# A change to a kernel

A Trainium2 kernel in Tile. Each change is traced through the code before it is run; then its result is given, and at the end why.

## The inputs

From the reference program:

~~~python
kernel_name = 'mk_hybrid_d2_jaxref_r8_bc2f41'
~~~

The reference program's inputs, by name, type and shape:

~~~text
L0_attn_a_x: float32 [4, 512, 128]
L0_attn_a_Wq: float32 [128, 128]
L0_attn_a_Wk: float32 [128, 128]
L0_attn_a_Wv: float32 [128, 128]
L0_attn_a_Wo: float32 [128, 128]
L0_attn_b_Wq: float32 [128, 128]
L0_attn_b_Wk: float32 [128, 128]
L0_attn_b_Wv: float32 [128, 128]
L0_attn_b_Wo: float32 [128, 128]
L0_attn_b_bo: float32 [128]
L0_attn_b_proj: float32 [16, 32, 8]
L0_ffn_gate_w: float32 [8, 128]
L0_ffn_w1: float32 [8, 128, 128]
L0_ffn_b1: float32 [8, 128]
L0_ffn_w2: float32 [8, 128, 128]
L0_ffn_b2: float32 [8, 128]
L0_ffn_w3: float32 [8, 128, 128]
L0_ffn_b3: float32 [8, 128]
L0_ffn_sw1: float32 [256, 128]
L0_ffn_sw2: float32 [256, 128]
L0_ffn_sw3: float32 [128, 256]
L1_attn_a_Wq: float32 [128, 512]
L1_attn_a_Wk: float32 [128, 512]
L1_attn_a_Wv: float32 [128, 512]
L1_attn_a_Wa: float32 [128, 512]
L1_attn_a_ba: float32 [512]
L1_attn_a_Wo: float32 [512, 128]
L1_attn_a_gamma: float32 [128]
L1_attn_a_beta: float32 [128]
L1_attn_b_wq: float32 [128, 128]
L1_attn_b_wk: float32 [128, 128]
L1_attn_b_wv: float32 [128, 128]
L1_attn_b_wo: float32 [128, 128]
L1_attn_b_gn_w: float32 [128]
L1_attn_b_gn_b: float32 [128]
L1_ffn_w_gate: float32 [352, 128]
L1_ffn_w_up: float32 [352, 128]
L1_ffn_w_down: float32 [128, 352]
~~~

## The kernel

This version passes the check below. Parts that the changes do not touch are left out, as marked.

~~~python
from contextlib import ExitStack, contextmanager
import numpy as np
import concourse.bass as bass
import concourse.tile as tile
from concourse import mybir
F32 = mybir.dt.float32
BF16 = mybir.dt.np(mybir.dt.bfloat16)
U32 = mybir.dt.uint32
AF = mybir.ActivationFunctionType
ALU = mybir.AluOpType
AX = mybir.AxisListType
P = 128
B, T = 4, 512
NT = B * T // P
J = T // P
H, DH = 16, 8
NG, HG = 4, 4
M = 32
E = 8
NH, DI = 8, 64
FF, NF, BLK = 352, 3, 16
def _constants():
# ... lines 23 to 33 left out
    c["first"] = np.tile(np.arange(E, 0, -1, dtype=f), (P, 1))
    c["two"] = (r[:, None] // DI == np.arange(2)[None, :]).astype(f)
    lev = np.zeros((P, 6, 64), f)
    for l in range(6):
        right = r[(r >> l) & 1 == 1]
        lev[:, l, :] = ((r[:, None] >> (l + 1)) == (right[None, :] >> (l + 1))) & ((r[:, None] >> l) & 1 == 0)
    c["lev"] = lev.reshape(P, -1)
    lo, hi = f(np.log(1.0 - 0.999)), f(np.log(1.0 - 0.9))
    gam = (f(1.0) - np.exp(np.linspace(lo, hi, H, dtype=f)).astype(f)).astype(np.float64)
    dist = r[None, :] - r[:, None]
    dec = np.where(dist[:, None, :] >= 0, gam[None, :, None] ** np.maximum(dist, 0)[:, None, :], 0.0)
# ... lines 45 to 55 left out
def _heads32(w):
    out = np.zeros(w.shape[:-1] + (H, 32), w.dtype)
    out[..., :DH] = w.reshape(w.shape[:-1] + (H, DH))
    return out.reshape(w.shape[:-1] + (H * 32,))
def _rows32(w):
    t = _heads32(w.T).T.reshape(NG, P, w.shape[1])
    return t.transpose(1, 0, 2).reshape(P, -1)
def _chunks(w):
    return w.reshape(-1, P, w.shape[1]).transpose(1, 0, 2).reshape(P, -1)
def _pad_rows(w, n):
    out = np.zeros((n, w.shape[1]), w.dtype)
    out[:w.shape[0]] = w
    return out
def _arrange(**a):
# ... lines 70 to 78 left out
    o["bo"] = np.tile(a["L0_attn_b_bo"], J)[None, :]
# ... lines 80 to 93 left out
    return {k: np.ascontiguousarray(v) for k, v in o.items()}
def _bc(ap, n):
    return ap.unsqueeze(len(ap.shape)).to_broadcast(list(ap.shape) + [n])
def _over(ap, n):
    return ap.unsqueeze(1).to_broadcast([ap.shape[0], n] + list(ap.shape[1:]))
class Net:
    def __init__(self, ctx, tc, d):
        self.tc, self.nc, self.d = tc, tc.nc, d
        nc = self.nc
        self.acts = ctx.enter_context(tc.tile_pool(name="acts", bufs=1))
        self.stat = ctx.enter_context(tc.tile_pool(name="stat", bufs=2))
        self.psum = None
        self.X = self.acts.tile([P, NT, P], F32, tag="X", name="X")
# ... lines 107 to 112 left out
        self.eps = self.acts.tile([P, 1], F32, tag="eps", name="eps")
        nc.vector.memset(self.eps, 1e-5)
        self.ones = self.acts.tile([1, P], F32, tag="ones", name="ones")
        nc.vector.memset(self.ones, 1.0)
        self.ident = self.k["ident"]
        self.quantized = None
    @contextmanager
    def banks(self, single, pairs):
        pool = lambda name, bufs: self.tc.tile_pool(name=name, bufs=bufs, space=bass.MemoryType.PSUM)
        with ExitStack() as ctx:
            self.psum = ctx.enter_context(pool("psum", single))
            self.pairs = ctx.enter_context(pool("pairs", pairs)) if pairs else None
            yield
    def load(self, pool, names):
        for name in names:
            src = self.d[name]
            self.k[name] = pool.tile(list(src.shape), src.dtype, tag=name, name=self.nm(name))
            self.nc.sync.dma_start(self.k[name], src)
    def nm(self, s):
        self.n += 1
        return f"{s}_{self.n}"
    def bank(self, shape=(P, T)):
        return self.psum.tile(list(shape), F32, tag="bank", name=self.nm("bank"))
    def new(self, pool, shape, tag, **kw):
        return pool.tile(list(shape), F32, tag=tag, name=self.nm(tag), **kw)
    def xb(self, b):
        return self.X[:, b * J:(b + 1) * J, :]
    def rstd(self, var, tag):
        nc = self.nc
        r = self.new(self.stat, var.shape, tag)
        nc.scalar.activation(r, var, AF.Sqrt, bias=self.eps)
        nc.vector.reciprocal(r, r)
        return r
    def norm(self, src):
        nc = self.nc
        mv = self.new(self.stat, [P, NT, 2], "mv")
        for i in range(NT):
            st = self.new(self.stat, [P, 6], "bn", bufs=4)
            nc.vector.bn_stats(st, src(i))
            nc.vector.bn_aggr(mv[:, i, :], st)
        r = self.rstd(mv[:, :, 1], "rstd")
        def make(pool, b, tag):
            xn = self.new(pool, [P, J, P], tag)
            for j in range(J):
                i = b * J + j
                nc.vector.tensor_scalar(xn[:, j, :], src(i), mv[:, i, 0:1], r[:, i:i + 1], ALU.subtract, ALU.mult)
            return xn
        return make
    def transposed(self, pool, xn, tag, scale=None, bias=None):
        nc = self.nc
        out = self.new(pool, [P, T], tag)
        ps = self.bank()
        for j in range(J):
            nc.tensor.transpose(ps[:, j * P:(j + 1) * P], xn[:, j, :], self.ident)
        if scale is None:
            nc.scalar.copy(out, ps)
        else:
            nc.scalar.activation(out, ps, AF.Identity, scale=scale, bias=bias)
        return out
    def xi(self, i):
        return self.X[:, i, :]
    def mm(self, out, lhsT, rhs, start=True, stop=True):
        self.nc.tensor.matmul(out, lhsT=lhsT, rhs=rhs, start=start, stop=stop)
    def add_x(self, b, ps):
        self.nc.vector.tensor_tensor(self.xb(b), self.xb(b), ps.rearrange("p (j d) -> p j d", d=P), ALU.add)
    def attention(self):
        nc, k = self.nc, self.k
        wa = k["wa"]
        wq, wk, wv, wo = (wa[:, i * P:(i + 1) * P] for i in range(4))
        scale = float(np.float32(1.0) / np.sqrt(np.float32(DH)))
        by_query = (((0, 0), (1, P)), ((2, 0),), ((3, 0),))
        by_key = (((0, 0),), ((1, 0), (3, 3 * P)), ((2, 0),))
        ALL = range(HG)
        with ExitStack() as ctx:
            tp = lambda name, bufs: ctx.enter_context(self.tc.tile_pool(name="a_" + name, bufs=bufs))
            big, mid, pt = tp("big", 1), tp("mid", 2), tp("pt", 3)
            pair = lambda: self.pairs.tile([P, 2, T], F32, tag="pair", name=self.nm("pair"))
# ... lines 190 to 200 left out
            ots = {}
            def prepare(b):
                xs = self.transposed(mid, norm(mid, b, "xn"), "xnT")
                for w, pads, t in ((wq, qs, "qc"), (wk, ks, "kc")):
                    ps = self.bank()
                    self.mm(ps, w, xs)
                    c = self.new(mid, [P, T], t)
                    nc.scalar.copy(c, ps)
                    for h in range(H):
                        nc.sync.dma_start(pads[b % 2][32 * (h % HG):32 * (h % HG) + DH, h // HG, :], c[h * DH:(h + 1) * DH, :])
                ps = self.bank()
                for j in range(J):
                    self.mm(ps[:, j * P:(j + 1) * P], xs[:, j * P:(j + 1) * P], wv)
                nc.scalar.copy(vs[b % 2][:, :, :, :DH], ps.rearrange("p (j h d) -> p j h d", j=J, d=DH))
                ots[b] = self.new(mid, [P, NG, T], "ot")
# ... lines 216 to 232 left out
            def shifted(g):
                b, G = divmod(g, NG)
                ps = self.bank()
                for c in range(J):
                    nc.tensor.transpose(ps[:, c * P:(c + 1) * P], tops[g % 2][:, c, :], self.ident)
                qm = self.new(mid, [P, T], "qm")
                nc.vector.tensor_tensor(qm, qs[b % 2][:, G, :], ps, ALU.subtract)
                return qm
            def weigh(g, qm, step):
# ... lines 242 to 251 left out
                for h in range(2):
                    w = pt.tile([P, 2, T], F32, tag=f"w{h}", name=self.nm(f"w{h}"))
# ... lines 254 to 259 left out
                return ws
            def values(g, po, ws, step):
                b, G = divmod(g, NG)
                for c, o in step:
                    for i in ALL:
                        r = slice(32 * i, 32 * i + 32)
                        self.mm(po[r, c * P:], vs[b % 2][:, c, 4 * G + i, :], ws[i // 2][:, i % 2, o:o + T - c * P],
                                start=(c == 0), stop=(step is by_key[-1]))
            def project(b):
                ot = ots.pop(b)
                mg = self.new(mid, [P, J, P], "mg")
                for half in range(2):
                    ps = pair()
                    for jj in range(2):
                        j = 2 * half + jj
                        for G in range(NG):
                            nc.tensor.transpose(ps[:, jj, G * P:(G + 1) * P], ot[:, G, j * P:(j + 1) * P], self.ident)
                    num = ps.rearrange("p j (h r) -> p j h r", r=32)
                    den = self.new(mid, [P, 2, H], "den")
                    nc.vector.tensor_scalar(den, num[:, :, :, DH], 1e-12, None, ALU.max)
                    nc.vector.reciprocal(den, den)
                    nc.vector.tensor_tensor(mg[:, 2 * half:2 * half + 2, :].rearrange("p j (h d) -> p j h d", d=DH),
                                            num[:, :, :, :DH], _bc(den, DH), ALU.mult)
                mT = self.transposed(mid, mg, "mT")
                ps = self.bank()
                for j in range(J):
                    self.mm(ps[:, j * P:(j + 1) * P], mT[:, j * P:(j + 1) * P], wo)
                self.add_x(b, ps)
# ... lines 288 to 314 left out
    def experts(self):
        nc, k = self.nc, self.k
        we, ws = k["we"], k["ws"]
# ... lines 318 to 320 left out
        with ExitStack() as ctx:
            tp = lambda name, bufs: ctx.enter_context(self.tc.tile_pool(name="e_" + name, bufs=bufs))
# ... lines 323 to 342 left out
            def pick(out, x):
                red(m, x, ALU.max)
                tt(out, x, _bc(m, E), ALU.is_equal)
                tt(out, out, first, ALU.mult)
                red(m, out, ALU.max)
                tt(out, out, _bc(m, E), ALU.is_equal)
# ... lines 349 to 356 left out
            for b in range(B):
# ... lines 358 to 378 left out
                waiting = []
                def into_y(src, rhs, begin=False, end=False):
                    for j in range(J):
                        self.mm(py[:, j * P:(j + 1) * P], src[:, j * P:(j + 1) * P], rhs,
                                start=(begin and j == 0), stop=(end and j == J - 1))
                def second(e, h, x3):
                    ps = self.bank()
                    self.mm(ps, w2[:, e * P:(e + 1) * P], h)
                    y = self.new(sm, [P, T], "y")
                    nc.vector.scalar_tensor_tensor(y, ps, b2[:, e:e + 1], x3, ALU.add, ALU.mult)
                    waiting.append((y, self.ident))
                ahead = None
                begun = False
                for e in range(E):
# ... lines 393 to 404 left out
                    if len(waiting) > 1:
                        into_y(*waiting.pop(0), begin=not begun)
                        begun = True
                second(*ahead)
                for c in range(2):
# ... lines 410 to 415 left out
                    nc.vector.tensor_tensor(y, h, p2, ALU.mult)
                    into_y(*waiting.pop(0))
                    waiting.append((y, sw3[:, c * P:(c + 1) * P]))
                while waiting:
                    into_y(*waiting.pop(0), end=not waiting)
                self.add_x(b, py)
    def favor(self):
        nc, k = self.nc, self.k
        wb = k["wb"]
        wq, wk, wv, wo = (wb[:, i * P:(i + 1) * P] for i in range(4))
        pb = wb[:, 4 * P:]
        A = DH + 1
        scale, rm, eps = 1.0 / float(np.sqrt(DH)), 1.0 / float(np.sqrt(M)), 1e-6
        with ExitStack() as ctx:
            tp = lambda name, bufs: ctx.enter_context(self.tc.tile_pool(name="f_" + name, bufs=bufs))
            mid, sm = tp("mid", 2), tp("sm", 3)
            norm = self.norm(self.xi)
            def features(xs, w, tag):
                ps = self.bank()
                self.mm(ps, w, xs)
# ... lines 436 to 454 left out
            for b in range(B):
# ... lines 456 to 465 left out
                W = HG * A
# ... lines 467 to 500 left out
    def gated(self):
        nc, k = self.nc, self.k
        wg = k["wg"]
        wq, wk, wv, wa, wo = (wg[:, i * T:(i + 1) * T] for i in range(5))
        gs = k["gs"]
        lev = k["lev"].bitcast(U32)
        with ExitStack() as ctx:
            tp = lambda name, bufs: ctx.enter_context(self.tc.tile_pool(name="g_" + name, bufs=bufs))
            big, mid, qf, sm = tp("big", 1), tp("mid", 2), tp("qf", 6), tp("sm", 4)
            norm = self.norm(self.xi)
            res = [norm(big, b, f"res{b}") for b in range(B)]
            norm = self.norm(lambda i: res[i // J][:, i % J, :])
            def prepare(b):
                xs = self.transposed(mid, norm(mid, b, "xn"), "xnT", scale=gs[:, NG:NG + 1], bias=gs[:, NG + 1:NG + 2])
                pairs = []
                pd = self.bank([P, J * NG * 4])
                dd = pd.rearrange("p (j q x) -> p j q x", q=NG, x=4)
                for p in range(NG):
                    c = slice(p * P, (p + 1) * P)
                    pq, pk, pa = self.bank(), self.bank(), self.bank()
                    self.mm(pa, wa[:, c], xs)
                    self.mm(pk, wk[:, c], xs)
                    self.mm(pq, wq[:, c], xs)
                    Q, K, A = (self.new(qf, [P, T], n) for n in ("Q", "K", "A"))
                    nc.scalar.activation(A, pa, AF.Sigmoid, bias=gs[:, p:p + 1])
                    nc.scalar.copy(K, pk)
                    kk, qk = self.new(mid, [P, T], "kk"), self.new(mid, [P, T], "qk")
                    nc.scalar.activation(kk, pk, AF.Square)
                    nc.vector.tensor_tensor(qk, pq, K, ALU.mult)
                    nc.vector.tensor_tensor(Q, pq, A, ALU.mult)
                    for j in range(J):
                        t = slice(j * P, (j + 1) * P)
                        self.mm(dd[:, j, p, 0:2], qk[:, t], k["two"])
                        self.mm(dd[:, j, p, 2:4], kk[:, t], k["two"])
                    pairs.append((Q, K, A))
                dg = self.new(mid, [P, J, NG, 2], "dg")
                nc.scalar.copy(dg, dd[:, :, :, 0:2])
                rn = self.new(mid, [P, J, NG, 2], "rn")
                nc.vector.tensor_scalar(rn, dd[:, :, :, 2:4], 1e-24, None, ALU.max)
                nc.scalar.activation(rn, rn, AF.Sqrt)
                nc.vector.reciprocal(rn, rn)
                V = self.new(mid, [P, J, T], "V")
                for j in range(J):
                    ps = self.bank()
                    self.mm(ps, xs[:, j * P:(j + 1) * P], wv)
                    nc.vector.tensor_tensor(V[:, j, :].rearrange("p (h d) -> p h d", d=DI),
                                            ps.rearrange("p (h d) -> p h d", d=DI),
                                            _bc(rn[:, j].rearrange("p q x -> p (q x)"), DI), ALU.mult)
                return pairs, dg, V
            def halves(t, l):
                v = t.rearrange("p (n two w) -> p n two w", two=2, w=1 << l)
                return v[:, :, 0, :], v[:, :, 1, :]
            def attend(b, two, pairs, dg, V, ot):
                heads = [(p, hh) for p in two for hh in range(2)]
                rows = [slice(0, DI), slice(DI, P)]
                W, tot, banks = {}, {}, {}
                for p, hh in heads:
                    w = self.new(sm, [P, J, P], "w", bufs=8)
                    nc.gpsimd.tensor_tensor(w, _over(self.ident, J), _bc(dg[:, :, p, hh], P), ALU.mult)
                    W[p, hh] = [w]
                for p in two:
                    tot[p] = pairs[p][2]
                for l in range(9):
                    for p in two:
                        Q, K, _ = pairs[p]
                        for hh in range(2):
                            r = rows[hh]
                            w = W[p, hh][0]
                            if l < 6:
                                if l % 2 == 0:
                                    banks[p, hh] = self.bank([P, 2, J, 64])
                                ps = banks[p, hh]
                                for c in range(J):
                                    t = slice(c * P, (c + 1) * P)
                                    self.mm(ps[:, l % 2, c, :], K[r, t], halves(Q[r, t], l)[1])
                                out = halves(w.rearrange("p c t -> p (c t)"), l)[1]
                                nb, wd = P >> (l + 1), 1 << l
                                mask = _over(lev[:, l * 64:(l + 1) * 64], J)
                                nc.vector.copy_predicated(
                                    w.rearrange("p c (n two w) -> p c n two w", two=2, w=wd)[:, :, :, 1, :],
                                    mask.rearrange("p c (n w) -> p c n w", w=wd),
                                    ps[:, l % 2].rearrange("p c (n w) -> p c n w", w=wd))
                            elif l == 6:
                                ps = self.bank([DI, J, DI])
                                for c in range(J):
                                    self.mm(ps[:, c, :], K[r, c * P:c * P + DI], Q[r, c * P + DI:(c + 1) * P])
                                nc.scalar.copy(w[:DI, :, DI:], ps)
                            else:
                                n = P if l == 7 else 2 * P
                                ps = self.bank([P, 2, n])
                                for i in range(2):
                                    ks, qs = (2 * i * P, (2 * i + 1) * P) if l == 7 else (i * P, 2 * P)
                                    self.mm(ps[:, i, :], K[r, ks:ks + P], Q[r, qs:qs + n])
                                o = self.new(sm, [P, 2, n], f"w{l}")
                                nc.scalar.copy(o, ps)
                                W[p, hh].append(o)
                        if l < 8:
                            n, wd = T >> (l + 1), 1 << l
                            tl, tr = halves(tot[p], 0)
                            tl, tr = tl.rearrange("p n w -> p (n w)"), tr.rearrange("p n w -> p (n w)")
                            qr, kl = halves(Q, l)[1], halves(K, l)[0]
                            nc.vector.tensor_tensor(qr, qr, _bc(tl, wd), ALU.mult)
                            nc.gpsimd.tensor_tensor(kl, kl, _bc(tr, wd), ALU.mult)
                            if l < 7:
                                t = self.new(sm, [P, n], f"t{l}", bufs=2)
                                nc.gpsimd.tensor_tensor(t, tl, tr, ALU.mult)
                                tot[p] = t
                for p in two:
                    po = self.bank()
                    for hh in range(2):
                        w, w7, w8 = W[p, hh]
                        h = 2 * p + hh
                        v = lambda c: V[:, c, h * DI:(h + 1) * DI]
                        o = po[rows[hh], :]
                        for c in range(J):
                            self.mm(o[:, c * P:(c + 1) * P], v(c), w[:, c, :], start=(c == 0), stop=False)
                        for i in range(2):
                            self.mm(o[:, (2 * i + 1) * P:(2 * i + 2) * P], v(2 * i), w7[:, i, :], start=False, stop=False)
                        for i in range(2):
                            self.mm(o[:, 2 * P:], v(i), w8[:, i, :], start=False, stop=(i == 1))
                    nc.scalar.copy(ot[:, p, :], po)
            ready = prepare(0)
            for b in range(B):
                nc.gpsimd.tensor_tensor(self.xb(b), self.xb(b), res[b], ALU.add)
                ot = self.new(big, [P, NG, T], "ot")
                attend(b, (0, 1), *ready, ot)
                attend(b, (2, 3), *ready, ot)
                ready = prepare(b + 1) if b + 1 < B else None
                ps = self.bank()
                for j in range(J):
                    for p in range(NG):
                        self.mm(ps[:, j * P:(j + 1) * P], ot[:, p, j * P:(j + 1) * P], wo[:, p * P:(p + 1) * P],
                                start=(p == 0), stop=(p == NG - 1))
                self.add_x(b, ps)
    def fp4(self, pool, dst, src):
        nc = self.nc
        n = src.shape[1]
        nb = n // BLK
        blk = lambda t: t.rearrange("p (n k) -> p n k", k=BLK)
        ts, stt = nc.vector.tensor_scalar, nc.vector.scalar_tensor_tensor
        sc, rc = self.new(pool, [P, nb], f"sc{n}"), self.new(pool, [P, nb], f"rc{n}")
        nc.vector.tensor_reduce(sc, blk(src), AX.X, ALU.max, apply_absolute_value=True)
        ts(sc, sc, 1.0 / 6.0, 1e-12, ALU.mult, ALU.max)
        nc.vector.reciprocal(rc, sc)
        ts(sc, sc, 0.5, None, ALU.mult)
        z, a, s, u = (self.new(pool, [P, n], f"{t}{n}") for t in "zasu")
        nc.gpsimd.tensor_tensor(blk(z), blk(src), _bc(rc, BLK), ALU.mult)
        nc.scalar.activation(a, z, AF.Abs)
        ts(s, a, 0.25, None, ALU.is_gt)
        ts(u, a, 5.0, 2.0, ALU.is_gt, ALU.mult)
        stt(s, a, 0.75, s, ALU.is_gt, ALU.add)
        stt(u, a, 3.5, u, ALU.is_gt, ALU.add)
        stt(s, a, 1.25, s, ALU.is_gt, ALU.add)
        stt(u, a, 2.5, u, ALU.is_gt, ALU.add)
        stt(s, a, 1.75, s, ALU.is_gt, ALU.add)
        stt(s, u, 2.0, s, ALU.mult, ALU.add)
        stt(s.bitcast(U32), z.bitcast(U32), 0x80000000, s.bitcast(U32), ALU.bitwise_and, ALU.bitwise_or)
        nc.gpsimd.tensor_tensor(blk(dst), blk(s), _bc(sc, BLK), ALU.mult)
    def quantized_weights(self):
# ... lines 660 to 662 left out
        wT = self.acts.tile([P, 2 * FF], F32, tag="fwT", name="fwT")
        dT = self.acts.tile([P, NF * P], F32, tag="fdT", name="fdT")
        with self.tc.tile_pool(name="qw", bufs=1) as pool:
# ... lines 666 to 684 left out
    def fp4_ffn(self):
        nc = self.nc
        wT, dT = self.quantized_weights()
        with ExitStack() as ctx:
            tp = lambda name, bufs: ctx.enter_context(self.tc.tile_pool(name="q_" + name, bufs=bufs))
# ... lines 690 to 733 left out
    def retention(self):
        nc, k = self.nc, self.k
        wr = k["wr"]
        wq, wk = wr[:, :P], wr[:, P:2 * P]
        o = 2 * P
        wqp, wkp, wvp, wo = (wr[:, o + i * T:o + (i + 1) * T] for i in range(4))
        gw, gb = (wr[:, o + 4 * T + i * NG:o + 4 * T + (i + 1) * NG] for i in range(2))
        dec = k["dec"].rearrange("p (h t) -> p h t", t=P)
        with ExitStack() as ctx:
            tp = lambda name, bufs: ctx.enter_context(self.tc.tile_pool(name="r_" + name, bufs=bufs))
# ... lines 744 to 746 left out
            def states(b):
                xnT[b] = xs = self.transposed(mid, norm(mid, b, "xn"), "xnT")
                ps = self.bank()
                self.mm(ps, wq, xs)
                qd = self.new(mid, [P, T], "qd")
                nc.vector.tensor_tensor(qd, ps, k["qdec"], ALU.mult)
                v = self.new(mid, [P, J, T], "v")
                pk = self.bank([P, J, P])
                for j in range(J):
                    t = slice(j * P, (j + 1) * P)
                    self.mm(pk[:, j, :], xs[:, t], wk)
                    ps = self.bank()
                    self.mm(ps, xs[:, t], wvp)
                    nc.scalar.copy(v[:, j, :], ps)
                kd = self.new(mid, [P, J, P], "kd")
                nc.vector.tensor_tensor(kd, pk, _over(k["kdec"], J), ALU.mult)
                S = [None]
                for c in range(J - 1):
                    ps = self.bank()
                    self.mm(ps, kd[:, c, :], v[:, c, :])
                    s = self.new(mid, [P, T], f"S{c}")
                    nc.vector.tensor_tensor(s, ps, k["same"], ALU.mult)
                    if c:
                        nc.vector.scalar_tensor_tensor(s, S[c], k["cdec"], s, ALU.mult, ALU.add)
                    S.append(s)
                return qd, v, S
            def weigh(b, G):
# ... lines 774 to 789 left out
                return ws
            def values(G, ws, qd, v, S, y):
                po = self.bank()
                for c in range(J):
                    t = slice(c * P, (c + 1) * P)
                    if c:
                        self.mm(po[:, t], S[c][:, G * P:(G + 1) * P], qd[:, t], stop=False)
                    for i in range(HG):
                        h = 4 * G + i
                        self.mm(po[32 * i:32 * i + 32, t], v[:, c, 32 * h:32 * h + 32], ws[i][:, c, :], start=(c == 0))
                nc.scalar.copy(y[:, G, :], po)
# ... lines 801 to 843 left out
    def store(self, out):
        ov = out.rearrange("(n p) d -> p n d", p=P)
        for b in range(B):
            self.nc.sync.dma_start(ov[:, b * J:(b + 1) * J, :], self.xb(b))
LAYERS = (
    (("attention", "experts", "favor", "experts"),
     ("wa", "kone", "identb", "lateb", "ws", "first", "we", "b3", "wb", "mhalf", "own", "bo")),
    (("gated", "fp4_ffn", "retention", "fp4_ffn"),
     ("gs", "wg", "two", "lev", "wf", "wr", "qdec", "kdec", "same", "cdec", "dec", "avg")),
)
BANKS = {"attention": (2, 3)}
def program(tc, d, out, layers=LAYERS):
    with ExitStack() as ctx:
        net = Net(ctx, tc, d)
        for i, (stages, names) in enumerate(layers):
            with tc.tile_pool(name=f"layer{i}", bufs=1, reuse_waits="tile") as pool:
                net.load(pool, names)
                for s in stages:
                    with net.banks(*BANKS.get(s, (8, 0))):
                        getattr(net, s)()
        net.store(out)
def kernel(**inputs):
# ... lines 866 to 869 left out
    for name, a in {**_arrange(**inputs), **_constants()}.items():
        arrays[f"in_{name}_dram"] = a
        d[name] = nc.dram_tensor(f"in_{name}_dram", a.shape, mybir.dt.from_np(a.dtype), kind="ExternalInput").ap()
    out = nc.dram_tensor("out_0_dram", (B * T, P), F32, kind="ExternalOutput").ap()
# ... lines 874 to 878 left out
~~~

## The check

Each version is built for the chip and then run in the instruction-level simulator with its race detector on. The run must end, and the outputs must be finite and agree with the reference within bounds. A version can fail by a data race, a semaphore race, a deadlock, NaN or inf, wrong values, a read of memory that it has not written, or a refusal by the build. The simulator fills memory that was never written with NaN and refuses most reads of bytes that still belong to an earlier tile. Tile gives a tile its slot at its first write; tiles of one tag take their slots in the order in which the code first writes them, while other ready work may be reordered; a deadlock over slots is found when the kernel is built. The race detector takes semaphore waits and drains, with what follows from them, as order. Queue order serves between TensorE's matmuls and transposes, except in the row-tile case below; on another engine it does not order a compute instruction's write after an earlier compute instruction's read, whatever the distance. It also counts as data races, when nothing orders them, two engines on one PSUM bank and 32-partition quadrant, reads included; two matmuls from different row tiles of one tiling mode into one bank and quadrant; and two Pool instructions in which different Q7 cores both read or both write the same 16 partitions, the cores being counted from each operand's start partition. A wait on an engine's compute instruction covers its earlier compute instructions. Most reads of SBUF or PSUM bytes last written under another tensor's name are refused, padding included.

## Change 1, to the kernel above

~~~diff
--- before.py
+++ after.py
@@ -38,6 +38,7 @@
         right = r[(r >> l) & 1 == 1]
         lev[:, l, :] = ((r[:, None] >> (l + 1)) == (right[None, :] >> (l + 1))) & ((r[:, None] >> l) & 1 == 0)
     c["lev"] = lev.reshape(P, -1)
+    c["tri"] = r[:, None] <= r[None, :]
     lo, hi = f(np.log(1.0 - 0.999)), f(np.log(1.0 - 0.9))
     gam = (f(1.0) - np.exp(np.linspace(lo, hi, H, dtype=f)).astype(f)).astype(np.float64)
     dist = r[None, :] - r[:, None]
@@ -114,6 +115,8 @@
         nc.vector.memset(self.eps, 1e-5)
         self.ones = self.acts.tile([1, P], F32, tag="ones", name="ones")
         nc.vector.memset(self.ones, 1.0)
+        self.onesp = self.acts.tile([P, 1], F32, tag="onesp", name="onesp")
+        nc.vector.memset(self.onesp, 1.0)
         self.ident = self.k["ident"]
         self.quantized = None
     @contextmanager
@@ -500,138 +503,301 @@
                 self.add_x(b, ps)
     def gated(self):
         nc, k = self.nc, self.k
-        wg = k["wg"]
+        wg, gs = k["wg"], k["gs"]
         wq, wk, wv, wa, wo = (wg[:, i * T:(i + 1) * T] for i in range(5))
+        tri = k["tri"].bitcast(U32)
+        tt = nc.vector.tensor_tensor
+        rows = [slice(0, DI), slice(DI, P)]
+        chunks = [slice(c * P, (c + 1) * P) for c in range(J)]
+        with ExitStack() as ctx:
+            tp = lambda c, name, bufs: c.enter_context(self.tc.tile_pool(name="g_" + name, bufs=bufs))
+            big = tp(ctx, "big", 1)
+            before = ctx.enter_context(ExitStack())
+            mid = tp(before, "mid", 2)
+            mv = self.new(big, [P, NT, 2], "mv")
+            for i in range(NT):
+                st = self.new(self.stat, [P, 6], "bn", bufs=4)
+                nc.vector.bn_stats(st, self.xi(i))
+                nc.vector.bn_aggr(mv[:, i, :], st)
+            r1 = self.rstd(mv[:, :, 1], "rstd")
+            r2 = self.new(big, [P, NT], "r2")
+            tt(r2, mv[:, :, 1], r1, ALU.mult)
+            tt(r2, r2, r1, ALU.mult)
+            r2 = self.rstd(r2, "rstd2")
+            tt(r2, r2, r1, ALU.mult)
+            nba = self.new(big, [P, NG], "nba")
+            nc.vector.tensor_scalar(nba, gs[:, :NG], -1.0, None, ALU.mult)
+            run = self.new(big, [P, J, P], "run")
+            nc.gpsimd.memset(run, 1.0)
+            nc.gpsimd.memset(run[:, :, 0:1], 0.0)
+            run = run.rearrange("p c t -> p (c t)")
+            same = self.new(big, [P, P], "same")
+            nc.gpsimd.memset(same, 0.0)
+            for r in rows:
+                nc.gpsimd.memset(same[r, r], 1.0)
+            edge = self.new(big, [P, B, 2, NG, J], "edge")
+            rn = self.new(big, [P, B, J, NG, 2], "rn")
+            xs, D, KD = [], [], []
+            def scaled(pool, b, tag, r):
+                xn = self.new(pool, [P, J, P], tag)
+                for j in range(J):
+                    i = b * J + j
+                    nc.vector.tensor_scalar(xn[:, j, :], self.xi(i), mv[:, i, 0:1], r[:, i:i + 1], ALU.subtract, ALU.mult)
+                return xn
+            def gates(b):
+                xs.append(self.new(big, [P, T], f"xs{b}"))
+                ps = self.bank()
+                xn = scaled(mid, b, "xn", r2)
+                for j in range(J):
+                    nc.tensor.transpose(ps[:, chunks[j]], xn[:, j, :], self.ident)
+                nc.scalar.activation(xs[b], ps, AF.Identity, scale=gs[:, NG:NG + 1], bias=gs[:, NG + 1:NG + 2])
+                D.append(self.new(big, [P, NG, T], f"D{b}"))
+                C = D[b]
+                at = lambda t, i: t.rearrange("p g (c t) -> p g c t", t=P)[:, :, :, i]
+                for p in range(NG):
+                    ps = self.bank()
+                    self.mm(ps, wa[:, p * P:(p + 1) * P], xs[b])
+                    nc.scalar.activation(C[:, p, :], ps, AF.Exp, scale=-1.0, bias=nba[:, p:p + 1])
+                ed = self.new(mid, [P, NG, T], "ed")
+                for h in range(2):
+                    two = slice(2 * h, 2 * h + 2)
+                    nc.scalar.activation(C[:, two, :], C[:, two, :], AF.Ln, bias=1.0)
+                    for p in (2 * h, 2 * h + 1):
+                        nc.vector.tensor_tensor_scan(C[:, p, :], run, C[:, p, :], 0.0, ALU.mult, ALU.add)
+                    nc.gpsimd.tensor_copy(edge[:, b, 0, two], at(C[:, two, :], P // 2 - 1))
+                    for p in (2 * h, 2 * h + 1):
+                        c = C[:, p, :].rearrange("p (c t) -> p c t", t=P)
+                        nc.gpsimd.tensor_tensor(c, c, _bc(edge[:, b, 0, p], P), ALU.subtract)
+                    nc.scalar.activation(ed[:, two, :], D[b][:, two, :], AF.Exp)
+                nc.gpsimd.tensor_copy(edge[:, b, 1], at(D[b], P - 1))
+                return ed
+            def keys(b, ed):
+                KD.append(self.new(big, [P, NG, T], f"KD{b}"))
+                pd = self.bank([P, J, NG, 2])
+                for p in range(NG):
+                    ps = self.bank()
+                    self.mm(ps, wk[:, p * P:(p + 1) * P], xs[b])
+                    kk = self.new(mid, [P, T], "kk")
+                    nc.scalar.activation(kk, ps, AF.Square)
+                    tt(KD[b][:, p, :], ps, ed[:, p, :], ALU.mult)
+                    for j in range(J):
+                        self.mm(pd[:, j, p, :], kk[:, chunks[j]], k["two"])
+                nc.vector.tensor_scalar(rn[:, b], pd, 1e-24, None, ALU.max)
+            with self.tc.manual_schedule(engines={mybir.EngineType.PE}):
+                eds = {0: gates(0), 1: gates(1)}
+                keys(0, eds.pop(0))
+                eds[2] = gates(2)
+                keys(1, eds.pop(1))
+                eds[3] = gates(3)
+                keys(2, eds.pop(2))
+                ok = self.new(big, [P, B * 2 * NG * J], "ok")
+                nc.vector.tensor_scalar(ok, edge.rearrange("p b e g c -> p (b e g c)"), 30.0, None, ALU.is_le)
+                one = self.new(big, [P, 1], "one")
+                nc.vector.tensor_reduce(one, ok, AX.X, ALU.min)
+                ps = self.bank([1, 1])
+                self.mm(ps, one, self.onesp)
+                flag = big.tile([1, 1], mybir.dt.int32, tag="flag", name=self.nm("flag"))
+                nc.vector.tensor_scalar(flag, ps, P - 0.5, None, ALU.is_ge)
+                keys(3, eds.pop(3))
+                nc.scalar.activation(rn, rn, AF.Sqrt)
+                nc.vector.reciprocal(rn, rn)
+            def by_token(pool, b, j, V):
+                ps = self.bank()
+                self.mm(ps, xs[b][:, chunks[j]], wv)
+                tt(V[:, j, :].rearrange("p (h d) -> p h d", d=DI), ps.rearrange("p (h d) -> p h d", d=DI),
+                   _bc(rn[:, b, j].rearrange("p q x -> p (q x)"), DI), ALU.mult)
+            def project(b, pool, ot):
+                res = scaled(pool, b, "res", r1)
+                nc.gpsimd.tensor_tensor(self.xb(b), self.xb(b), res, ALU.add)
+                ps = self.bank()
+                for j in range(J):
+                    for p in range(NG):
+                        self.mm(ps[:, chunks[j]], ot[:, p, chunks[j]], wo[:, p * P:(p + 1) * P],
+                                start=(p == 0), stop=(p == NG - 1))
+                self.add_x(b, ps)
+            before.close()
+            fine = nc.values_load(flag, min_val=0, max_val=1)
+            with self.tc.If(fine > 0) as choice:
+                with ExitStack() as arm:
+                    self.chunked(arm, tp, D, KD, edge, same, tri, wq, xs, by_token, project)
+            with choice.Else():
+                with ExitStack() as arm:
+                    self.closed(arm, tp, wq, wk, wa, xs, by_token, project)
+    def chunked(self, arm, tp, D, KD, edge, same, tri, wq, xs, by_token, project):
+        nc = self.nc
+        tt = nc.vector.tensor_tensor
+        rows = [slice(0, DI), slice(DI, P)]
+        chunks = [slice(c * P, (c + 1) * P) for c in range(J)]
+        once, two = tp(arm, "once", 1), tp(arm, "two", 2)
+        ws = [self.new(once, [P, 2, T], f"w{i}") for i in range(3)]
+        for w in ws:
+            nc.gpsimd.memset(w, 0.0)
+        done = 0
+        def prepare(b, st):
+            st.update(Q=self.new(two, [P, NG, T], "Q"), V=self.new(two, [P, J, T], "V"), R=[None],
+                      K=self.new(once, [P, NG, J - 1, P], "kt"))
+            f = self.new(two, [P, J - 1, NG], "f")
+            def queries(p):
+                if p == 0:
+                    for h in range(2):
+                        nc.scalar.activation(D[b][:, 2 * h:2 * h + 2, :], D[b][:, 2 * h:2 * h + 2, :], AF.Exp, scale=-1.0)
+                    nc.gpsimd.tensor_tensor(f.rearrange("p c g -> p g c"), edge[:, b, 0, :, 1:], edge[:, b, 1, :, :J - 1], ALU.add)
+                    nc.scalar.activation(f, f, AF.Exp, scale=-1.0)
+                ps = self.bank()
+                self.mm(ps, wq[:, p * P:(p + 1) * P], xs[b])
+                tt(st["Q"][:, p, :], ps, D[b][:, p, :], ALU.mult)
+            def keys(p):
+                ps = self.bank([P, J - 1, P])
+                for c in range(J - 1):
+                    nc.tensor.transpose(ps[:, c, :], KD[b][:, p, chunks[c]], self.ident)
+                nc.scalar.copy(st["K"][:, p], ps)
+            def states(c):
+                fm = self.new(two, [P, NG, P], "fm")
+                nc.gpsimd.tensor_tensor(fm, _over(same, NG), _bc(f[:, c, :], P), ALU.mult)
+                ps = self.bank([P, NG, P])
+                for p in range(NG):
+                    self.mm(ps[:, p, :], st["K"][:, p, c, :], st["V"][:, c, p * P:(p + 1) * P])
+                r = self.new(two, [P, NG, P], f"R{c}")
+                if c:
+                    tt(r, ps, st["R"][c], ALU.add)
+                    tt(r, r, fm, ALU.mult)
+                else:
+                    tt(r, ps, fm, ALU.mult)
+                st["R"].append(r)
+            order = [lambda p=p: queries(p) for p in range(NG)]
+            order += [lambda j=j: by_token(two, b, j, st["V"]) for j in range(J)]
+            order += [lambda p=p: keys(p) for p in range(NG)]
+            order += [lambda c=c: states(c) for c in range(J - 1)]
+            return order
+        def scores(b, st, p):
+            nonlocal done
+            ps = self.pairs.tile([P, 2, J, P], F32, tag="pair", name=self.nm("pair"))
+            for c in range(J):
+                for hh in range(2):
+                    self.mm(ps[:, hh, c, :], KD[b][rows[hh], p, chunks[c]], st["Q"][rows[hh], p, chunks[c]])
+            w = ws[done % 3]
+            done += 1
+            flat = lambda t: t.rearrange("p h (c t) -> p (h c) t", t=P)
+            nc.vector.copy_predicated(flat(w), _over(tri, 2 * J), ps.rearrange("p h c t -> p (h c) t"))
+            return w
+        def values(b, st, p, w, ot):
+            po = self.bank()
+            for c in range(1, J):
+                self.mm(po[:, chunks[c]], st["R"][c][:, p, :], st["Q"][:, p, chunks[c]], start=(c == 1), stop=False)
+            for c in range(J):
+                for hh in range(2):
+                    h = 2 * p + hh
+                    self.mm(po[rows[hh], chunks[c]], st["V"][:, c, h * DI:(h + 1) * DI], w[:, hh, chunks[c]], start=False, stop=(c == J - 1))
+            nc.scalar.copy(ot[:, p, :], po)
+        with self.tc.manual_schedule(engines={mybir.EngineType.PE}):
+            st = {}
+            for piece in prepare(0, st):
+                piece()
+            for b in range(B):
+                ot = self.new(once, [P, NG, T], "ot")
+                after = {}
+                todo = prepare(b + 1, after) if b + 1 < B else []
+                ahead = None
+                for p in range(NG):
+                    now = scores(b, st, p)
+                    for piece in todo[4 * p:4 * p + 4]:
+                        piece()
+                    if ahead is not None:
+                        values(b, st, p - 1, ahead, ot)
+                    ahead = now
+                values(b, st, NG - 1, ahead, ot)
+                project(b, two, ot)
+                st = after
+    def closed(self, arm, tp, wq, wk, wa, xs, by_token, project):
+        nc, k = self.nc, self.k
         gs = k["gs"]
         lev = k["lev"].bitcast(U32)
-        with ExitStack() as ctx:
-            tp = lambda name, bufs: ctx.enter_context(self.tc.tile_pool(name="g_" + name, bufs=bufs))
-            big, mid, qf, sm = tp("big", 1), tp("mid", 2), tp("qf", 6), tp("sm", 4)
-            norm = self.norm(self.xi)
-            res = [norm(big, b, f"res{b}") for b in range(B)]
-            norm = self.norm(lambda i: res[i // J][:, i % J, :])
-            def prepare(b):
-                xs = self.transposed(mid, norm(mid, b, "xn"), "xnT", scale=gs[:, NG:NG + 1], bias=gs[:, NG + 1:NG + 2])
-                pairs = []
-                pd = self.bank([P, J * NG * 4])
-                dd = pd.rearrange("p (j q x) -> p j q x", q=NG, x=4)
-                for p in range(NG):
-                    c = slice(p * P, (p + 1) * P)
-                    pq, pk, pa = self.bank(), self.bank(), self.bank()
-                    self.mm(pa, wa[:, c], xs)
-                    self.mm(pk, wk[:, c], xs)
-                    self.mm(pq, wq[:, c], xs)
-                    Q, K, A = (self.new(qf, [P, T], n) for n in ("Q", "K", "A"))
-                    nc.scalar.activation(A, pa, AF.Sigmoid, bias=gs[:, p:p + 1])
-                    nc.scalar.copy(K, pk)
-                    kk, qk = self.new(mid, [P, T], "kk"), self.new(mid, [P, T], "qk")
-                    nc.scalar.activation(kk, pk, AF.Square)
-                    nc.vector.tensor_tensor(qk, pq, K, ALU.mult)
-                    nc.vector.tensor_tensor(Q, pq, A, ALU.mult)
-                    for j in range(J):
-                        t = slice(j * P, (j + 1) * P)
-                        self.mm(dd[:, j, p, 0:2], qk[:, t], k["two"])
-                        self.mm(dd[:, j, p, 2:4], kk[:, t], k["two"])
-                    pairs.append((Q, K, A))
-                dg = self.new(mid, [P, J, NG, 2], "dg")
-                nc.scalar.copy(dg, dd[:, :, :, 0:2])
-                rn = self.new(mid, [P, J, NG, 2], "rn")
-                nc.vector.tensor_scalar(rn, dd[:, :, :, 2:4], 1e-24, None, ALU.max)
-                nc.scalar.activation(rn, rn, AF.Sqrt)
-                nc.vector.reciprocal(rn, rn)
-                V = self.new(mid, [P, J, T], "V")
-                for j in range(J):
-                    ps = self.bank()
-                    self.mm(ps, xs[:, j * P:(j + 1) * P], wv)
-                    nc.vector.tensor_tensor(V[:, j, :].rearrange("p (h d) -> p h d", d=DI),
-                                            ps.rearrange("p (h d) -> p h d", d=DI),
-                                            _bc(rn[:, j].rearrange("p q x -> p (q x)"), DI), ALU.mult)
-                return pairs, dg, V
-            def halves(t, l):
-                v = t.rearrange("p (n two w) -> p n two w", two=2, w=1 << l)
-                return v[:, :, 0, :], v[:, :, 1, :]
-            def attend(b, two, pairs, dg, V, ot):
-                heads = [(p, hh) for p in two for hh in range(2)]
-                rows = [slice(0, DI), slice(DI, P)]
-                W, tot, banks = {}, {}, {}
-                for p, hh in heads:
-                    w = self.new(sm, [P, J, P], "w", bufs=8)
-                    nc.gpsimd.tensor_tensor(w, _over(self.ident, J), _bc(dg[:, :, p, hh], P), ALU.mult)
-                    W[p, hh] = [w]
-                for p in two:
-                    tot[p] = pairs[p][2]
-                for l in range(9):
-                    for p in two:
-                        Q, K, _ = pairs[p]
-                        for hh in range(2):
-                            r = rows[hh]
-                            w = W[p, hh][0]
-                            if l < 6:
-                                if l % 2 == 0:
-                                    banks[p, hh] = self.bank([P, 2, J, 64])
-                                ps = banks[p, hh]
-                                for c in range(J):
-                                    t = slice(c * P, (c + 1) * P)
-                                    self.mm(ps[:, l % 2, c, :], K[r, t], halves(Q[r, t], l)[1])
-                                out = halves(w.rearrange("p c t -> p (c t)"), l)[1]
-                                nb, wd = P >> (l + 1), 1 << l
-                                mask = _over(lev[:, l * 64:(l + 1) * 64], J)
-                                nc.vector.copy_predicated(
-                                    w.rearrange("p c (n two w) -> p c n two w", two=2, w=wd)[:, :, :, 1, :],
-                                    mask.rearrange("p c (n w) -> p c n w", w=wd),
-                                    ps[:, l % 2].rearrange("p c (n w) -> p c n w", w=wd))
-                            elif l == 6:
-                                ps = self.bank([DI, J, DI])
-                                for c in range(J):
-                                    self.mm(ps[:, c, :], K[r, c * P:c * P + DI], Q[r, c * P + DI:(c + 1) * P])
-                                nc.scalar.copy(w[:DI, :, DI:], ps)
-                            else:
-                                n = P if l == 7 else 2 * P
-                                ps = self.bank([P, 2, n])
-                                for i in range(2):
-                                    ks, qs = (2 * i * P, (2 * i + 1) * P) if l == 7 else (i * P, 2 * P)
-                                    self.mm(ps[:, i, :], K[r, ks:ks + P], Q[r, qs:qs + n])
-                                o = self.new(sm, [P, 2, n], f"w{l}")
-                                nc.scalar.copy(o, ps)
-                                W[p, hh].append(o)
-                        if l < 8:
-                            n, wd = T >> (l + 1), 1 << l
-                            tl, tr = halves(tot[p], 0)
-                            tl, tr = tl.rearrange("p n w -> p (n w)"), tr.rearrange("p n w -> p (n w)")
-                            qr, kl = halves(Q, l)[1], halves(K, l)[0]
-                            nc.vector.tensor_tensor(qr, qr, _bc(tl, wd), ALU.mult)
-                            nc.gpsimd.tensor_tensor(kl, kl, _bc(tr, wd), ALU.mult)
-                            if l < 7:
-                                t = self.new(sm, [P, n], f"t{l}", bufs=2)
-                                nc.gpsimd.tensor_tensor(t, tl, tr, ALU.mult)
-                                tot[p] = t
-                for p in two:
-                    po = self.bank()
-                    for hh in range(2):
-                        w, w7, w8 = W[p, hh]
-                        h = 2 * p + hh
-                        v = lambda c: V[:, c, h * DI:(h + 1) * DI]
-                        o = po[rows[hh], :]
+        rows = [slice(0, DI), slice(DI, P)]
+        sm = tp(arm, "closed", 1)
+        def halves(t, l):
+            v = t.rearrange("p (n two w) -> p n two w", two=2, w=1 << l)
+            return v[:, :, 0, :], v[:, :, 1, :]
+        def attend(b, p, V, ot):
+            c = slice(p * P, (p + 1) * P)
+            pq, pk, pa = self.bank(), self.bank(), self.bank()
+            self.mm(pa, wa[:, c], xs[b])
+            self.mm(pk, wk[:, c], xs[b])
+            self.mm(pq, wq[:, c], xs[b])
+            Q, K, tot, qk = (self.new(sm, [P, T], n) for n in ("Q", "K", "A", "qk"))
+            nc.scalar.activation(tot, pa, AF.Sigmoid, bias=gs[:, p:p + 1])
+            nc.scalar.copy(K, pk)
+            nc.vector.tensor_tensor(qk, pq, K, ALU.mult)
+            nc.vector.tensor_tensor(Q, pq, tot, ALU.mult)
+            pd = self.bank([P, J, 2])
+            for j in range(J):
+                self.mm(pd[:, j, :], qk[:, j * P:(j + 1) * P], k["two"])
+            dg = self.new(sm, [P, J, 2], "dg")
+            nc.scalar.copy(dg, pd)
+            W = []
+            for hh in range(2):
+                w = self.new(sm, [P, J, P], f"w{hh}")
+                nc.gpsimd.tensor_tensor(w, _over(self.ident, J), _bc(dg[:, :, hh], P), ALU.mult)
+                W.append([w])
+            for l in range(9):
+                for hh in range(2):
+                    r = rows[hh]
+                    w = W[hh][0]
+                    if l < 6:
+                        ps = self.bank([P, J, 64])
                         for c in range(J):
-                            self.mm(o[:, c * P:(c + 1) * P], v(c), w[:, c, :], start=(c == 0), stop=False)
+                            t = slice(c * P, (c + 1) * P)
+                            self.mm(ps[:, c, :], K[r, t], halves(Q[r, t], l)[1])
+                        wd = 1 << l
+                        mask = _over(lev[:, l * 64:(l + 1) * 64], J)
+                        nc.vector.copy_predicated(
+                            w.rearrange("p c (n two w) -> p c n two w", two=2, w=wd)[:, :, :, 1, :],
+                            mask.rearrange("p c (n w) -> p c n w", w=wd),
+                            ps.rearrange("p c (n w) -> p c n w", w=wd))
+                    elif l == 6:
+                        ps = self.bank([DI, J, DI])
+                        for c in range(J):
+                            self.mm(ps[:, c, :], K[r, c * P:c * P + DI], Q[r, c * P + DI:(c + 1) * P])
+                        nc.scalar.copy(w[:DI, :, DI:], ps)
+                    else:
+                        n = P if l == 7 else 2 * P
+                        ps = self.bank([P, 2, n])
                         for i in range(2):
-                            self.mm(o[:, (2 * i + 1) * P:(2 * i + 2) * P], v(2 * i), w7[:, i, :], start=False, stop=False)
-                        for i in range(2):
-                            self.mm(o[:, 2 * P:], v(i), w8[:, i, :], start=False, stop=(i == 1))
-                    nc.scalar.copy(ot[:, p, :], po)
-            ready = prepare(0)
-            for b in range(B):
-                nc.gpsimd.tensor_tensor(self.xb(b), self.xb(b), res[b], ALU.add)
-                ot = self.new(big, [P, NG, T], "ot")
-                attend(b, (0, 1), *ready, ot)
-                attend(b, (2, 3), *ready, ot)
-                ready = prepare(b + 1) if b + 1 < B else None
-                ps = self.bank()
-                for j in range(J):
-                    for p in range(NG):
-                        self.mm(ps[:, j * P:(j + 1) * P], ot[:, p, j * P:(j + 1) * P], wo[:, p * P:(p + 1) * P],
-                                start=(p == 0), stop=(p == NG - 1))
-                self.add_x(b, ps)
+                            ks, qs = (2 * i * P, (2 * i + 1) * P) if l == 7 else (i * P, 2 * P)
+                            self.mm(ps[:, i, :], K[r, ks:ks + P], Q[r, qs:qs + n])
+                        o = self.new(sm, [P, 2, n], f"w{l}{hh}")
+                        nc.scalar.copy(o, ps)
+                        W[hh].append(o)
+                if l < 8:
+                    n, wd = T >> (l + 1), 1 << l
+                    tl, tr = halves(tot, 0)
+                    tl, tr = tl.rearrange("p n w -> p (n w)"), tr.rearrange("p n w -> p (n w)")
+                    qr, kl = halves(Q, l)[1], halves(K, l)[0]
+                    nc.vector.tensor_tensor(qr, qr, _bc(tl, wd), ALU.mult)
+                    nc.gpsimd.tensor_tensor(kl, kl, _bc(tr, wd), ALU.mult)
+                    if l < 7:
+                        t = self.new(sm, [P, n], f"t{l}")
+                        nc.gpsimd.tensor_tensor(t, tl, tr, ALU.mult)
+                        tot = t
+            po = self.bank()
+            for hh in range(2):
+                w, w7, w8 = W[hh]
+                h = 2 * p + hh
+                v = lambda c: V[:, c, h * DI:(h + 1) * DI]
+                o = po[rows[hh], :]
+                for c in range(J):
+                    self.mm(o[:, c * P:(c + 1) * P], v(c), w[:, c, :], start=(c == 0), stop=False)
+                for i in range(2):
+                    self.mm(o[:, (2 * i + 1) * P:(2 * i + 2) * P], v(2 * i), w7[:, i, :], start=False, stop=False)
+                for i in range(2):
+                    self.mm(o[:, 2 * P:], v(i), w8[:, i, :], start=False, stop=(i == 1))
+            nc.scalar.copy(ot[:, p, :], po)
+        for b in range(B):
+            ot, V = self.new(sm, [P, NG, T], "ot"), self.new(sm, [P, J, T], "V")
+            for j in range(J):
+                by_token(sm, b, j, V)
+            for p in range(NG):
+                attend(b, p, V, ot)
+            project(b, sm, ot)
     def fp4(self, pool, dst, src):
         nc = self.nc
         n = src.shape[1]
@@ -848,10 +1014,10 @@
 LAYERS = (
     (("attention", "experts", "favor", "experts"),
      ("wa", "kone", "identb", "lateb", "ws", "first", "we", "b3", "wb", "mhalf", "own", "bo")),
-    (("gated", "fp4_ffn", "retention", "fp4_ffn"),
-     ("gs", "wg", "two", "lev", "wf", "wr", "qdec", "kdec", "same", "cdec", "dec", "avg")),
+    (("gated", "fp4_ffn"), ("gs", "wg", "two", "tri", "lev", "wf")),
+    (("retention", "fp4_ffn"), ("wr", "qdec", "kdec", "same", "cdec", "dec", "avg")),
 )
-BANKS = {"attention": (2, 3)}
+BANKS = {"attention": (2, 3), "gated": (4, 2)}
 def program(tc, d, out, layers=LAYERS):
     with ExitStack() as ctx:
         net = Net(ctx, tc, d)
~~~

### Trace

1. The hunks in order.
- `_constants`: adds `c["tri"]`, a [128,128] comparison.
- `__init__`: adds `onesp` [P,1] in `acts`, set by a VectorE memset.
- `gated`: new front end with pools `g_big` (1 buffer) and `g_mid` (2), persistent tiles `mv, r2, nba, run, same, edge, rn, xs0..3, D0..3, KD0..3`, an int32 `flag`, and a runtime `If`.
- `chunked`: the main arm, with pools `once` and `two`, 3 rotating `w` tiles, and PSUM tags `bank` and `pair`.
- `closed`: the old algorithm, one head pair at a time.
- `LAYERS` is split in three, and `BANKS["gated"]` becomes (4, 2).

2. PSUM total. `bank` is 2 KiB × 4 bufs. `pair` is [P,2,J,P] fp32 = 4 KiB, two banks, × 2 bufs. That is 4 + 4 = 8 banks, exactly the memory. In `closed`, `pa, pk, pq` and then `pd` occupy four, and each has an evacuating reader before the next is needed. In `keys`, `pd` stays open while one `ps` rotates through the other three. No slot cycle arises.

3. Gate arithmetic. `Exp` with scale -1 and bias `nba` gives exp(-(a+b)); `Ln` with bias 1.0 gives -log sigmoid. The scan multiplies its state by `run`, which is 0 at each chunk's first column, so it is a cumulative sum per chunk. `edge[:, b, 0]` is column 63, and it is subtracted; `edge[:, b, 1]` is column 127 afterwards. `KD` = k·exp(D) and `Q` = q·exp(-D), so a score carries exp(cum_s - cum_t), the product of gates s+1..t. The old code gives the same: its diagonal has no gate, and level 0 uses `Q = pq*A`.

4. State carry. `f[c]` = exp(-(mid_{c+1} + tail_c)) moves a state from chunk c's midpoint to the next one's. `states(0)` makes R[1], `states(1)` adds `st["R"][1]`, and `states(2)` makes R[3]. `values` reads R[1..3]. `same` keeps the 64×64 diagonal blocks of the two heads. The indices agree.

5. Accumulation in `values`. The c=1 matmul has `start=True` over all 128 output partitions and clears the whole bank's bits. Chunks 2 and 3 then find clear bits and overwrite. Chunk 0 is first written by `V`×`w` with `start=False`, again on clear bits. The Trainium skill's PSUM page states that `first_mm` clears the 2 KiB bank on every quadrant written, so no stale data is added. In `states` and `keys` every column block is one complete group.

6. Row tiles in `scores`. Head 0 uses K partitions 0–63 and writes `ps[:, 0]`; head 1 uses 64–127 and writes `ps[:, 1]`. Each half of a pair is one bank, so the row tiles never share one. The masked copy reads the whole pair after all eight matmuls.

7. Slots. `ed` has 2 bufs: slots 0 and 1 go to b=0,1; `keys(0)` reads ed0 before `gates(2)` takes its slot; the last trip, `gates(3)`, follows `keys(1)`. In `chunked`, `todo` has 4+4+4+3 = 15 pieces, taken as 4, 4, 4, 3. `kt`, with one buffer, is written in pieces 8–11 and consumed in 12–14, after the previous batch's states. `ws[done % 3]` returns to a tile after three scores, and its reader, `values`, runs one step behind. Positions outside `tri` keep the zeros of the initial memset.

8. Flag and norms. All four `gates` calls precede `ok`, so all of `edge` is written. The [1,1] sum is compared with 127.5, and `onesp` is written in `__init__`. `r2` becomes r1·rsqrt(var·r1²+eps), which reproduces the doubled norm since the first result has zero mean. `before.close()` removes `mid`, the top pool, after its last reader.

9. Space. `big` is near 76 KiB; `once` holds 12+6+8 = 26 KiB; `two` is near 52 KiB. With `X` at 8 KiB and layer weights such as `wg` at 10 KiB, the known part is well inside 208 KiB.

10. `tri` dtype. `r[:, None] <= r[None, :]` is boolean, while `two` beside it has `.astype(f)`. Then `k["tri"].bitcast(U32)` needs 4-byte elements to keep 128 columns. Whether the end of `_constants` casts every entry is left out, as is the start of `kernel`. This is an open risk of a build refusal, and it cannot be decided here.

11. Layer split. The second `fp4_ffn` runs without `wf`. `self.quantized` and the `acts` tiles `fwT`, `fdT` suggest a cached result; the deciding lines are left out.

12. Pool instructions with a nonzero start partition. The new code issues:
`nc.gpsimd.memset(run, 1.0)`, `nc.gpsimd.memset(run[:, :, 0:1], 0.0)`, `nc.gpsimd.memset(same, 0.0)`, then `nc.gpsimd.memset(same[r, r], 1.0)` for rows 0–63 and rows 64–127.
With cores counted from the operand's start, the last one has cores 0–3 writing partitions 64–127. Every full-height Pool instruction has cores 4–7 there. Is it ordered with its neighbours?
Backward: it overlaps the bytes of `memset(same, 0.0)`, a tracked write-after-write dependency, and a wait on that covers the two `run` memsets. The rows 0–63 memset uses cores 0–3 on other partitions, so no conflict arises.

13. Forward from it. The next Pool work is `nc.gpsimd.tensor_copy(edge[:, b, 0, two], at(C[:, two, :], P // 2 - 1))`, which writes partitions 64–127 with cores 4–7. Its bytes are `edge`, not `same`, so no byte dependency links the two. Its input comes from the scan on VectorE, which waits on Pool only for `run`, and `run`'s last write is issued before the `same` memsets. The scan's other input comes through ScalarE `Ln` and `Exp`, PE, and `xs`, none of which reads `same`. The first reader of `same` is `fm` in `chunked`, far later. So no printed semaphore path leads from the rows 64–127 memset to the first edge copy. The Trainium skill's GPSIMD page says consecutive Pool instructions are not a barrier between the cores; queue order therefore does not close this.

14. Can something else close it? A wait on a later Pool instruction would cover the memset, but the edge copy is itself the first such instruction. Tile may reorder ready work, yet the memset has no input and the next Pool operations are of the same full-height kind (edge copy, subtract), so moving it later gives it new unordered neighbours.

15. Weighing. The arithmetic, banks, written bits and slots close. Two doubts remain: the boolean `tri`, which rests on unseen lines and would be a refusal at build, and the pair `memset(same[64:128, 64:128])` with the edge copy, which by the check's rule on Q7 cores are two writers of the same 16 partitions with no order shown. The second rests on printed lines, so the forecast is a data race; a pass remains possible if the builder places a wait between the two.

Verdict before the run: it fails with a data race (chance of passing: 38 in 100).

### Result

The version passed the check.

## Why change 1 passed

A near version was refused by the build:

~~~text
ValueError: Not enough space for pool "g_two" with 52.125 kb per partition, max_allocated=0 in MemoryType.SB. There was 35.125 kb per partition left
  Pool allocated at kernel.py:513
  line 1039, in kernel: program(tc, d, out)
  line 1020, in program: with ExitStack() as ctx:
~~~

From that version to this one (the hunks that bear on the fault; 2 others are left out):

~~~diff
--- before.py
+++ after.py
@@ -512,5 +512,7 @@
         with ExitStack() as ctx:
             tp = lambda c, name, bufs: c.enter_context(self.tc.tile_pool(name="g_" + name, bufs=bufs))
-            big, mid = tp(ctx, "big", 1), tp(ctx, "mid", 2)
+            big = tp(ctx, "big", 1)
+            before = ctx.enter_context(ExitStack())
+            mid = tp(before, "mid", 2)
             mv = self.new(big, [P, NT, 2], "mv")
             for i in range(NT):
@@ -550,6 +552,7 @@
                     nc.tensor.transpose(ps[:, chunks[j]], xn[:, j, :], self.ident)
                 nc.scalar.activation(xs[b], ps, AF.Identity, scale=gs[:, NG:NG + 1], bias=gs[:, NG + 1:NG + 2])
-                C = self.new(mid, [P, NG, T], "C")
                 D.append(self.new(big, [P, NG, T], f"D{b}"))
+                C = D[b]
+                at = lambda t, i: t.rearrange("p g (c t) -> p g c t", t=P)[:, :, :, i]
                 for p in range(NG):
                     ps = self.bank()
@@ -562,12 +565,10 @@
                     for p in (2 * h, 2 * h + 1):
                         nc.vector.tensor_tensor_scan(C[:, p, :], run, C[:, p, :], 0.0, ALU.mult, ALU.add)
+                    nc.gpsimd.tensor_copy(edge[:, b, 0, two], at(C[:, two, :], P // 2 - 1))
                     for p in (2 * h, 2 * h + 1):
                         c = C[:, p, :].rearrange("p (c t) -> p c t", t=P)
-                        nc.gpsimd.tensor_tensor(D[b][:, p, :].rearrange("p (c t) -> p c t", t=P), c,
-                                                _bc(c[:, :, P // 2 - 1], P), ALU.subtract)
+                        nc.gpsimd.tensor_tensor(c, c, _bc(edge[:, b, 0, p], P), ALU.subtract)
                     nc.scalar.activation(ed[:, two, :], D[b][:, two, :], AF.Exp)
-                ends = lambda t, i: t.rearrange("p g (c t) -> p g c t", t=P)[:, :, :, i]
-                nc.gpsimd.tensor_copy(edge[:, b, 0], ends(C, P // 2 - 1))
-                nc.gpsimd.tensor_copy(edge[:, b, 1], ends(D[b], P - 1))
+                nc.gpsimd.tensor_copy(edge[:, b, 1], at(D[b], P - 1))
                 return ed
             def keys(b, ed):
@@ -615,4 +616,5 @@
                                 start=(p == 0), stop=(p == NG - 1))
                 self.add_x(b, ps)
+            before.close()
             fine = nc.values_load(flag, min_val=0, max_val=1)
             with self.tc.If(fine > 0) as choice:
~~~

The near version ran out of SBUF space in the `chunked` arm, and `before.close()` ahead of `self.tc.If(fine > 0)` is the line that keeps it legal. The near version held `mid` open through the arms. Its refusal says `g_two` needed 52.125 kb with 35.125 kb left, 17 kb short. That size recounts: with 2 buffers, `Q` 16, `V` 16, `fm` 4, `R0` to `R2` 12, `res` 4, plus `f`.

In the near version `mid` held `C` and `ed` at 8 KiB and `xn` and `kk` at 2 KiB, each twice, 40 KiB in all. Writing `C = D[b]` returns 16 KiB, giving 51.125 kb, still 1 kb too little. Closing `mid` returns the other 24 KiB, giving about 75.125 kb and leaving about 23 after `g_two`. These sums come from printed shapes; the intermediate form was not run. The close is sound because the last `mid` tiles (`ed`, `kk`) are read in `keys(3, eds.pop(3))`, before it.

Sharing `D[b]` needs one more line. The in-place subtract overwrites column 63, its own operand, so `nc.gpsimd.tensor_copy(edge[:, b, 0, two], ...)` saves that column first and the subtract reads `edge`. Tile tracks both dependencies.

The trace in hindsight. Steps 13 and 14 went wrong. From "no byte dependency links the two" they inferred that nothing orders `nc.gpsimd.memset(same[r, r], 1.0)` before the first `edge` copy. They assumed that Tile emits waits only along the printed byte paths, and step 14 weighed a reorder only as the memset moving later. Placed before the last write of `run`, the memset would be covered by the scan's wait on that write. Tile generates the semaphores and may reorder ready work, so the printed code could not establish a missing wait. The hazard the trace described, different Q7 cores on partitions 64–127, is real on trn2. The passing version contains that memset, and the detector reported no race in this run; which wait or placement protects it is not shown.

Step 9 called space "well inside 208 KiB" without forming the total. Its figures for `big`, `once` and `two` recount correctly, but it gave no size for `mid`. Step 8 noted `before.close()` only as removing the top pool, without seeing that the arm's space depends on it. Step 10's doubt about `tri` did not come true.

To carry over. When a change adds pools for a later phase, total them beside every pool still open at that point, and check that a scratch pool is closed only after its last reader. Under Tile, the lack of a printed byte dependency does not by itself prove that two Pool instructions are unordered.
